# A change to a kernel

A Trainium2 kernel in raw Bass. Each change is traced through the code before it is run; then its result is given, and at the end why.

## The inputs

From the reference program:

~~~python
kernel_name = 'mk_flamingo_gated_d4_seqx_r4_757df6'
~~~

The reference program's inputs, by name, type and shape:

~~~text
x: float32 [4, 512, 512]
itok_BxS_13_99985: int32 [4, 512]
ctx_2048: float32 [4, 512, 512]
mask_BxS2_ik0: int32 [4, 512]
g_xattn: float32 [4]
g_ffn: float32 [4]
L0_ffn_W_up: float32 [2048, 512]
L0_ffn_W_gate: float32 [2048, 512]
L0_ffn_W_down: float32 [512, 2048]
L1_xattn_Wq: float32 [512, 512]
L1_xattn_bq: float32 [512]
L1_xattn_Wkv: float32 [512, 1024]
L1_xattn_bkv: float32 [1024]
L1_xattn_Wp: float32 [512, 512]
L1_xattn_bp: float32 [512]
L1_ffn_w_gate: float32 [2048, 512]
L1_ffn_w_up: float32 [2048, 512]
L1_ffn_w_down: float32 [512, 2048]
L1_ffn_ln_weight: float32 [2048]
L2_xattn_Wq: float32 [512, 512]
L2_xattn_bq: float32 [512]
L2_xattn_Wk: float32 [512, 512]
L2_xattn_bk: float32 [512]
L2_xattn_Wv: float32 [512, 512]
L2_xattn_bv: float32 [512]
L2_xattn_Wo: float32 [512, 512]
L2_xattn_bo: float32 [512]
L2_xattn_ln_gamma: float32 [512]
L2_xattn_ln_beta: float32 [512]
L2_xattn_residual_scale: float32 []
L2_ffn_w_fc: float32 [2048, 512]
L2_ffn_w_proj: float32 [512, 2048]
L3_ffn_weight: float32 [512, 512]
L3_ffn_bias: float32 [512]
~~~

## The kernel

This version passes the check below. Parts that the changes do not touch are left out, as marked.

~~~python
from collections import namedtuple
from contextlib import ExitStack, contextmanager
import concourse.bass as bass
from concourse import mybir
ALU = mybir.AluOpType
ACT = mybir.ActivationFunctionType
F32 = mybir.dt.float32
F16 = mybir.dt.float16
I32 = mybir.dt.int32
I16 = mybir.dt.int16
AX = mybir.AxisListType
RADD = bass.bass_isa.ReduceOp.add
RMAX = bass.bass_isa.ReduceOp.max
P = 128
D = 512
DC = D // P
N = 2048
T = N // P
B = 4
GT = 512
G = N // GT
TG = GT // P
F = 2048
FC = F // P
H = 16
HD = D // H
# ... lines 27 to 29 left out
ROUND = 12582912.0
# ... lines 31 to 35 left out
class Steps:
    def __init__(self, engine, sem):
        self.engine, self.sem, self.base, self.n = engine, sem, 0, 0
    def done(self, instruction):
        self.n += 1
        instruction.then_inc(self.sem, 1)
        self.engine.wait_ge(self.sem, self.base + self.n)
    def later(self, instruction):
        self.n += 1
        instruction.then_inc(self.sem, 1)
    def catch_up(self):
        self.engine.wait_ge(self.sem, self.base + self.n)
    @contextmanager
    def loop(self, count, per):
        base, n = self.base, self.n
        with self.engine.Fori(0, count) as i:
            self.base, self.n = base + n + i * per, 0
            yield i
            assert self.n == per, self.n
        self.base, self.n = base, n + count * per
@contextmanager
def stage(k, *names):
    k.blocks += 1
    sems = [k.nc.alloc_semaphore(f"{n}_{k.blocks}") for n in names]
    with ExitStack() as ctx:
        k.stages += 1
        class Stage(namedtuple("Semaphores", names)):
            pass
        s = Stage(*sems)
        s.sb = lambda name, shape, dt: ctx.enter_context(k.nc.sbuf_tensor(f"s{k.stages}_{name}", shape, dt))
        s.block = ctx.enter_context(k.nc.Block())
        yield s
    k.nc.clear_and_free_semaphores(sems)
    k.nc.all_engine_barrier()
@contextmanager
def memory(k):
    with ExitStack() as ctx:
        k.stages += 1
        yield lambda name, shape, dt: ctx.enter_context(k.nc.sbuf_tensor(f"m{k.stages}_{name}", shape, dt))
def cols(i, n):
    return slice(i * n, (i + 1) * n)
# ... lines 77 to 115 left out
    R = 4
# ... lines 117 to 273 left out
def ternary_weights(k, w, out, scale, floor, add):
    rows, width = w.shape
    R, C = rows // P, width // P
    count = float(rows * width)
    SLAB = 2048
    S = R * width // SLAB
    with stage(k, *(f"slab{j}_loaded" for j in range(S)), "vsteps", "sum_ready", "total_ready", "slab_ready", "turned", "copied") as s:
        loaded = s[:S]
# ... lines 282 to 288 left out
        sums = s.sb("sums", [P, 1], F32)
        half = s.sb("half", [P, 2], F32)
        blocks = [(r, c) for r in range(R) for c in range(C)]
        BANK = 8
# ... lines 293 to 417 left out
        rows, width = w.shape
# ... lines 419 to 438 left out
def quantised_heads(k, src, w, bias, scale, sq=None, ints=None, parts=None):
# ... lines 440 to 448 left out
        inv = s.sb("inv", [P, H], F32)
# ... lines 450 to 526 left out
def quantised_values(k, cT, w, bias, values, sv):
    with stage(k, "bias_loaded", "vsteps", "projected", "biased", "numbers_ready", "turned", "copied") as s:
# ... lines 529 to 531 left out
        inv = s.sb("inv", [P, DC], F32)
# ... lines 533 to 558 left out
        def _(act):
            act.wait_ge(s.bias_loaded, 16)
            for n in range(DC * G):
                o, g = n // G, n % G
                act.wait_ge(s.projected, n + 1)
                act.activation(vT[:, o, cols(g, GT)], k.ps[:, n % 4, :], ACT.Identity,
                               bias=bias_c[:, o:o + 1]).then_inc(s.biased, 1)
# ... lines 566 to 583 left out
def attention_quantised(k, qT, sq, kT, values, o):
    LN255 = 5.541263545158426
    HALF = N // 2
    R = 3
    NT = H * T
    HEADS = H // R * R
    assert T % R == H % R == 1 and (NT - 4) % (2 * R) == 0
    with stage(k, "loaded0", "loaded1", "loaded2", "padded", "scored", "shift_ready", "exp_ready", "vsteps", "psteps",
               "values_ready", "turned", "half0_copied", "half1_copied", "mixed", "evacuated") as s:
        loaded = (s.loaded0, s.loaded1, s.loaded2)
        qs = s.sb("qs", [P, R, N], F16)
        ks = s.sb("ks", [P, R, N], F16)
        prob = s.sb("prob", [P, R, N], I16)
        probT = s.sb("probT", [P, R, T, P], F16)
        hv = s.sb("hv", [P, R, T, HD], F16)
        top2 = s.sb("top2", [P, 2], F32)
        ntop = s.sb("ntop", [P, 1], F32)
        shift = s.sb("shift", [P, R], F32)
        z = s.sb("z", [P, 2, NT], F32)
        sums = s.sb("sums", [P, NT], F32)
# ... lines 604 to 620 left out
        def _(pool):
# ... lines 622 to 626 left out
            def head_values(head):
                if head >= R:
                    pool.wait_ge(s.mixed, T * (head - R + 1))
                pool.tensor_copy(hv[:, head % R, :, :], values[:, :, cols(head, HD)]).then_inc(s.values_ready, 1)
# ... lines 631 to 641 left out
        def _(pe):
            def score(u, half, hb, t):
                for m in range(2):
                    j = pe.matmul(pair(u, half)[:, m, :], qs[:, hb, bass.ds(t * P, P)],
                                  ks[:, hb, cols(2 * half + m, 512)], start=True, stop=True)
                j.then_inc(s.scored, 1)
# ... lines 648 to 652 left out
            def mix(n, u, hb):
                pe.wait_ge(s.half0_copied, n + 2)
                pe.wait_ge(s.half1_copied, n + 1)
                for m in range(T):
                    j = pe.matmul(output, probT[:, u, m, :], hv[:, hb, m, :],
                                  start=(m == 0), stop=(m == T - 1))
                j.then_inc(s.mixed, 1)
# ... lines 660 to 701 left out
        def _(act):
            act.preload_act_table(ACT.Exp)
            def exp(n, u, half):
                act.activation(prob[:, u, cols(half, HALF)], pair(u, half).rearrange("p m n -> p (m n)"), ACT.Exp,
                               bias=shift[:, u:u + 1], scale=sq[:, bass.ds(n, 1)],
                               accum_out=z[:, half, bass.ds(n, 1)]).then_inc(s.exp_ready, 1)
            def copy(n, u):
                act.wait_ge(s.turned, 2 * n + 2)
                act.activation(probT[:, u, 8:16, :].rearrange("p m n -> p (m n)"), turned(1, I16),
                               ACT.Copy).then_inc(s.half1_copied, 1)
# ... lines 712 to 725 left out
        def _(dve):
# ... lines 727 to 739 left out
            def copy(n, u):
                dve.wait_ge(s.turned, 2 * n + 1)
                dve.tensor_copy(probT[:, u, 0:8, :].rearrange("p m n -> p (m n)"), turned(0, I16)
                                ).then_inc(s.half0_copied, 1)
# ... lines 744 to 802 left out
def quantised_rows(k, out, step, floor):
    R = 4
    with stage(k, "vsteps", "stats_ready", "var_ready", "rstd_ready", "numbers_ready", "turned", "copied") as s:
# ... lines 806 to 810 left out
        inv = s.sb("inv", [P, R], F32)
# ... lines 812 to 851 left out
def bit_ffn(k, xT, step, w, scale, gate):
    FW = 512
    NF = F // FW
    with stage(k, "lnw_loaded", "power_ready", "vsteps", "scales_ready", "ug_ready", "silu_ready", "hid_ready", "square_ready",
# ... lines 856 to 861 left out
        shifted = s.sb("shifted", [P, F], F32)
# ... lines 863 to 874 left out
        inv = s.sb("inv", [P, 1], F32)
# ... lines 876 to 958 left out
        def _(dve):
# ... lines 960 to 968 left out
            def step_of(t, u, more):
# ... lines 970 to 974 left out
                for f in range(NF):
# ... lines 976 to 989 left out
                    if f >= 2:
# ... lines 991 to 993 left out
                        last = dve.tensor_scalar(numbers[:, u, half], shifted[:, half], ROUND, None, ALU.subtract)
# ... lines 995 to 1007 left out
def transposed_projection(k, src, wT, bias, parts):
    with stage(k, "bias_loaded", "projected", "biased", "hi_ready", "lo_ready") as s:
# ... lines 1010 to 1027 left out
        def _(act):
            act.wait_ge(s.bias_loaded, 16)
            with act.Fori(0, G) as g:
                for o in range(DC):
                    act.wait_ge(s.lo_ready, DC * g)
                    act.wait_ge(s.projected, DC * g + o + 1)
                    act.activation(rows[:, o, :], k.ps[:, o, :], ACT.Identity,
                                   bias=bias_c[:, o:o + 1]).then_inc(s.biased, 1)
# ... lines 1036 to 1075 left out
    for r, (lq, lk) in enumerate(STACK):
        sp.dma_start(qs[cols(r, HD), b, :], qT[cols(a, HD), lq, c, :]).then_inc(loaded[b], 16)
        sp.dma_start(ks[cols(r, HD), b, :], kT[cols(a, HD), lk, c, :]).then_inc(loaded[b], 16)
def load_stacks(sp, s, loaded, qs, ks, qT, kT, per_head):
    for head in range(H):
        load_stack(sp, s, loaded, qs, ks, qT, kT, per_head, head)
def attention_clipped(k, qT, kT, values):
    SCALE = float(HD) ** -0.5
    S = D
    KT = S // P
    with stage(k, "even_loaded", "odd_loaded", "mask_loaded", "mask_ready", "scored", "clipped", "exp_ready", "mixed", "vsteps",
               "values_ready", "ones_ready",
               "sums_ready", "num_ready", "inverted", "divided", "hi_ready", "lo_ready", "even_stored", "odd_stored") as s:
        loaded = (s.even_loaded, s.odd_loaded)
        stored = (s.even_stored, s.odd_stored)
        qs = s.sb("qs", [P, 2, N], F16)
        ks = s.sb("ks", [P, 2, N], F16)
        hv = s.sb("hv", [P, 2, T, 2 * HD], F32)
# ... lines 1094 to 1097 left out
        prob = s.sb("prob", [P, 2, KT, S], F32)
        num = s.sb("num", [P, 2, S], F32)
        sums = s.sb("sums", [P, 2, S], F32)
        inv = s.sb("inv", [P, 2, S], F32)
# ... lines 1102 to 1121 left out
        def _(pe):
            pe.nop().then_inc(s.mixed, 2)
            def item(head, a, b, following):
                n = B * head + b
                for t in range(KT):
                    pe.wait_ge(s.clipped, KT * n + t + 1)
                    if following is not None:
                        score(*following, t)
                    if t == 0:
                        pe.wait_ge(s.num_ready, n + 1)
                    pe.wait_ge(s.exp_ready, KT * n + t + 1)
                    j = pe.matmul(k.ps[0:2 * HD, 4 + b % 2, :], hv[:, a, b * KT + t, :], prob[:, b % 2, t, :],
                                  start=(t == 0), stop=(t == KT - 1))
                j.then_inc(s.mixed, 1)
            def score(a, b, t):
                pe.matmul(k.ps[:, t, :], ks[:, a, b * S + t * P:b * S + (t + 1) * P],
                          qs[:, a, b * S:(b + 1) * S], start=True, stop=True).then_inc(s.scored, 1)
# ... lines 1139 to 1153 left out
        def _(act):
# ... lines 1155 to 1157 left out
            def exps(n, b):
                for t in range(KT):
                    act.wait_ge(s.clipped, KT * n + t + 1)
                    act.activation(prob[:, b % 2, t, :], prob[:, b % 2, t, :], ACT.Exp,
                                   bias=mbias[:, b * KT + t:b * KT + t + 1],
                                   scale=mscale[:, b * KT + t:b * KT + t + 1]).then_inc(s.exp_ready, 1)
            def numerator(head, parity, b):
                if b == 0:
                    act.wait_ge(s.divided, head + 1)
                act.wait_ge(s.sums_ready, B * head + b + 1)
                act.activation(num[cols(b, HD), parity, :], k.ps[0:HD, 4 + b % 2, :], ACT.Copy
                               ).then_inc(s.num_ready, 1)
# ... lines 1170 to 1173 left out
            def one_head(head, parity, parts_free=None, last=False):
                for b in range(B):
                    numerator(head, parity, b)
                    if not last or b < 2:
                        exps(B * head + b + 2, (b + 2) % B)
                    if b == 1 and parts_free is not None:
                        hi(head - 2, parity, parts_free)
# ... lines 1181 to 1194 left out
        def _(pool):
# ... lines 1196 to 1198 left out
            def head_values(head):
                if head >= 2:
                    pool.wait_ge(s.mixed, B * (head - 1) + 2)
                pool.tensor_copy(hv[:, head % 2, :, 0:HD], values[:, :, head, :]).then_inc(s.values_ready, 1)
            def divide(head):
                pool.wait_ge(s.num_ready, B * (head + 1) + 2)
                pool.wait_ge(s.inverted, B * (head + 1))
                if head:
                    pool.wait_ge(s.lo_ready, head)
                pool.tensor_tensor(out[:], num[:, head % 2, :], inv[:, head % 2, :], ALU.mult).then_inc(s.divided, 1)
# ... lines 1209 to 1223 left out
        def _(dve):
# ... lines 1225 to 1233 left out
            def gather(n, b, parity):
                v.catch_up()
                dve.wait_ge(s.mixed, n + 3)
                dve.tensor_copy(sums[cols(b, HD), parity, :], k.ps[HD:2 * HD, 4 + b % 2, :]).then_inc(s.sums_ready, 1)
            def invert(quarter, parity):
                v.later(dve.reciprocal(inv[:, parity, cols(quarter, P)], sums[:, parity, cols(quarter, P)]))
# ... lines 1240 to 1271 left out
def project_normalise_add(k, src, wT, gate):
    R = 4
    with stage(k, "loaded", "scaled", "beta_added", "projected", "biased", "vsteps", "var_ready", "rstd_ready",
# ... lines 1275 to 1288 left out
        def _(sp):
            sp.dma_start(rs[:], k.i.L2_xattn_residual_scale.partition_broadcast(P)).then_inc(s.loaded, 16)
            sp.dma_start(bo[:], k.i.L2_xattn_bo.partition_broadcast(P)).then_inc(s.loaded, 16)
            sp.dma_start(gamma[:], k.i.L2_xattn_ln_gamma.partition_broadcast(P)).then_inc(s.loaded, 16)
            sp.dma_start(beta[:], k.i.L2_xattn_ln_beta.partition_broadcast(P)).then_inc(s.loaded, 16)
# ... lines 1294 to 1304 left out
        def _(act):
            act.wait_ge(s.loaded, 64)
            act.activation(gamma[:], gamma[:], ACT.Copy, scale=k.gate[:, gate:gate + 1]).then_inc(s.scaled, 1)
            act.activation(beta[:], beta[:], ACT.Copy, scale=k.gate[:, gate:gate + 1]).then_inc(s.scaled, 1)
        @s.block.gpsimd
        def _(pool):
            pool.memset(power[:], -0.5).then_inc(s.scaled, 1)
            pool.wait_ge(s.scaled, 3)
            for t in range(T):
                pool.tensor_tensor(k.x[:, t, :], k.x[:, t, :], beta[:], ALU.add).then_inc(s.beta_added, 1)
# ... lines 1315 to 1321 left out
        def _(dve):
            v = Steps(dve, s.vsteps)
            dve.wait_ge(s.loaded, 64)
            v.done(dve.tensor_scalar(rs[:], rs[:], 0.0, 0.3, ALU.max, ALU.min))
            v.done(dve.tensor_tensor(rs2[:], rs[:], rs[:], ALU.mult))
            for i in range(T // R):
                for u in range(R):
                    dve.wait_ge(s.projected, R * i + u + 1)
                    dve.tensor_tensor(delta[:, u, :], k.ps[:, u, :], bo[:], ALU.add).then_inc(s.biased, 1)
# ... lines 1331 to 1335 left out
                dve.tensor_scalar(var[:], mv[:, :, 1], rs2[:, 0:1], LN_EPS, ALU.mult, ALU.add).then_inc(s.var_ready, 1)
# ... lines 1337 to 1355 left out
def quantised_weights(k, w, out, scale, kind):
    rows, width = w.shape
    R, C = rows // P, width // P
    SLAB = 2048
    S = R * width // SLAB
    BANK = 8
    with stage(k, *(f"slab{j}_loaded" for j in range(S)), "vsteps", "max_ready", "total_ready", "slab_ready", "turned", "copied") as s:
        loaded = s[:S]
# ... lines 1364 to 1369 left out
        inv = s.sb("inv", [P, R], F32)
        blocks = [(r, c) for r in range(R) for c in range(C)]
        @s.block.sync
        def _(sp):
            for j in range(S):
                per = SLAB // width if width < SLAB else 1
                sp.dma_start(nat[:, cols(j, SLAB)].rearrange("p (r c) -> p r c", r=per),
                             w.rearrange("(r p) c -> p r c", p=P)[:, cols(j, per), :]).then_inc(loaded[j], 16)
# ... lines 1378 to 1383 left out
        def _(dve):
            v = Steps(dve, s.vsteps)
            if kind == "fp8":
                for j in range(S):
                    dve.wait_ge(loaded[j], 16)
                    v.done(dve.tensor_reduce(part[:, j:j + 1], nat[:, cols(j, SLAB)], AX.X, ALU.max,
                                             apply_absolute_value=True))
                dve.tensor_reduce(top[:], part[:], AX.X, ALU.max).then_inc(s.max_ready, 1)
                tensor_scale(k, v, dve, s, top, total[:], scale, inv[:, 0:1])
            else:
                for j in range(S):
                    dve.wait_ge(loaded[j], 16)
# ... lines 1396 to 1399 left out
            for j in range(S):
                y = nat[:, cols(j, SLAB)]
                if kind == "fp8":
                    v.done(dve.tensor_scalar(y, y, inv[:, 0:1], None, ALU.mult))
                    fp8_round(v, dve, y, bits[:])
                    dve.tensor_tensor(numbers[:, cols(j, SLAB)], y, bits[:], ALU.subtract).then_inc(s.slab_ready, 1)
                    v.catch_up()
                    dve.wait_ge(s.slab_ready, j + 1)
                else:
# ... lines 1409 to 1411 left out
                    dve.tensor_scalar(numbers[:], nat[:], ROUND, None, ALU.subtract).then_inc(s.slab_ready, 1)
        @s.block.tensor
        def _(pe):
            for b in range(0, len(blocks), BANK):
                pe.wait_ge(s.slab_ready, -(-(b + BANK) * P // SLAB))
                if b >= 4 * BANK:
                    pe.wait_ge(s.copied, b // BANK - 3)
# ... lines 1419 to 1422 left out
        def _(act):
            for b in range(0, len(blocks), BANK):
                act.wait_ge(s.turned, b // BANK + 1)
                r, c = blocks[b]
                bank = k.ps16[:, b // BANK % 4, :]
                if C >= BANK:
                    act.activation(out[:, c:c + BANK, cols(r, P)], bank.rearrange("p (c n) -> p c n", n=P),
                                   ACT.Copy).then_inc(s.copied, 1)
                else:
                    act.activation(out[:, :, r * P:(r + BANK // C) * P].rearrange("p c (r n) -> p r c n", n=P),
                                   bank.rearrange("p (r c n) -> p r c n", c=C, n=P),
                                   ACT.Copy).then_inc(s.copied, 1)
def fp8_rows(k, out, scale):
    R = 4
    with stage(k, "vsteps", "stats_ready", "var_ready", "rstd_ready", "max_ready", "total_ready", "numbers_ready",
# ... lines 1438 to 1445 left out
        inv = s.sb("inv", [P, 1], F32)
# ... lines 1447 to 1453 left out
        def _(dve):
# ... lines 1455 to 1461 left out
            dve.tensor_reduce(top[:], amax[:], AX.X, ALU.max).then_inc(s.max_ready, 1)
# ... lines 1463 to 1475 left out
        def _(pe):
            with pe.Fori(0, T // R) as i:
                for u in range(R):
                    pe.wait_ge(s.numbers_ready, R * i + u + 1)
                    pe.wait_ge(s.copied, R * i)
                    for c in range(DC):
                        j = pe.transpose(k.ps16[:, u, cols(c, P)], numbers[:, u, cols(c, P)], k.ident[:])
                    j.then_inc(s.turned, 1)
        @s.block.scalar
        def _(act):
            with act.Fori(0, T // R) as i:
                for u in range(R):
                    act.wait_ge(s.turned, R * i + u + 1)
                    act.activation(out[:, :, bass.ds((R * i + u) * P, P)],
                                   k.ps16[:, u, 0:D].rearrange("p (c n) -> p c n", c=DC),
                                   ACT.Copy).then_inc(s.copied, 1)
def fp8_ffn(k, xT, wfc, wproj, sx, sfc, sproj, gate):
    with stage(k, "vsteps", "first_ready", "first_used", "max_ready", "total_ready", "scale_ready", "root_ready",
# ... lines 1494 to 1496 left out
        tops = s.sb("tops", [P, G * FC], F32)
# ... lines 1498 to 1510 left out
        def _(pe):
            def up(g, n, bank):
                for c in range(DC):
                    i = pe.matmul(k.ps[:, bank, :], wfc[:, c, cols(n, P)], xT[:, c, bass.ds(g * GT, GT)],
# ... lines 1515 to 1550 left out
        def _(pool):
# ... lines 1552 to 1559 left out
            with pool.Fori(0, G) as g:
                for n in range(FC):
                    pool.wait_ge(s.hid_ready, FC * g + max(n - A + 1, 0))
                    pool.wait_ge(s.magic_ready, FC * g + n + 1)
                    pool.tensor_tensor(summed[:, n % A, :], y[:, n % A, :], bits[:, n % A, :],
                                       ALU.add).then_inc(s.sum_ready, 1)
        @s.block.vector
        def _(dve):
            v = Steps(dve, s.vsteps)
            with dve.Fori(0, G) as g:
                for n in range(FC):
                    dve.wait_ge(s.first_ready, FC * g + n + 1)
                    dve.tensor_reduce(tops[:, bass.ds(g * FC + n, 1)], k.ps[:, n % 8, :], AX.X,
                                      ALU.max).then_inc(s.first_used, 1)
            dve.wait_ge(s.first_used, G * FC)
            v.done(dve.tensor_reduce(top[:], tops[:], AX.X, ALU.max))
            dve.tensor_scalar(top[:], top[:], 0.0, None, ALU.max).then_inc(s.max_ready, 1)
            v.done(dve.tensor_tensor(sxw[:], sx, sfc, ALU.mult))
            v.done(dve.tensor_tensor(factor[:], sproj, k.gate[:, gate:gate + 1], ALU.mult))
            dve.wait_ge(s.total_ready, 1)
            v.done(dve.tensor_tensor(total[:], total[:], sxw[:], ALU.mult))
            v.done(dve.tensor_tensor(total[:], total[:], total[:], ALU.mult))
            dve.tensor_scalar(sh[:], total[:], 1.0 / 448.0, 1e-6, ALU.mult, ALU.max).then_inc(s.scale_ready, 1)
            dve.wait_ge(s.scale_ready, 1)
            v.done(dve.tensor_tensor(factor[:], factor[:], sh[:], ALU.mult))
            with v.loop(G, FC) as g:
                def magic(n):
                    dve.wait_ge(s.square_ready, FC * g + n + 1)
                    v.done(dve.tensor_scalar(bits[:, n % A, :].bitcast(I32), y[:, n % A, :].bitcast(I32), 0x7F800000,
                                             None, ALU.bitwise_and))
                    dve.tensor_scalar(bits[:, n % A, :], bits[:, n % A, :], 2.0 ** -6, 1.5 * 2.0 ** 20, ALU.max,
                                      ALU.mult).then_inc(s.magic_ready, 1)
                def finish(n):
                    dve.wait_ge(s.hid_used, FC * g + max(n - Q + 1, 0))
                    dve.wait_ge(s.sum_ready, FC * g + n + 1)
                    dve.tensor_tensor(hid[:, n % Q, :], summed[:, n % A, :], bits[:, n % A, :],
                                      ALU.subtract).then_inc(s.hid_ready, 1)
                for n in range(FC):
                    magic(n)
                    if n:
                        finish(n - 1)
                finish(FC - 1)
                dve.wait_ge(s.hid_used, FC * (g + 1))
                for t in range(TG):
                    x = k.x[:, TG * g + t, :]
                    dve.scalar_tensor_tensor(x, k.ps[:, YB + t, :], factor[:, 0:1], x, ALU.mult,
                                             ALU.add).then_inc(s.y_used, 1)
# ... lines 1607 to 1734 stand in the diff
        bias_bc = s.sb("bias_bc", [P, D], F32)
        ws_col = s.sb("ws_col", [P, DC, P], F32)
        ws_bc = s.sb("ws_bc", [P, D], F32)
        y = s.sb("y", [P, 4, D], F32)
        @s.block.sync
        def _(sp):
            sp.dma_start(bias_bc[:], bias.partition_broadcast(P)).then_inc(s.bias_loaded, 16)
            out = k.x_out.rearrange("(t p) d -> p t d", p=P)
            for t in range(0, T, 4):
                sp.wait_ge(s.x_ready, t + 4)
                sp.dma_start(out[:, t:t + 4, :], k.x[:, t:t + 4, :]).then_inc(s.stored, 16)
            sp.wait_ge(s.stored, 16 * T // 4)
        @s.block.tensor
        def _(pe):
            pe.wait_ge(s.spread, DC)
            for c in range(DC):
                j = pe.matmul(k.ps[:, 7, cols(c, P)], ws_col[:, c, :], k.ident32[:], start=True, stop=True)
            j.then_inc(s.scale_ready, 1)
            with pe.Fori(0, T // 4) as i:
                for u in range(4):
                    pe.wait_ge(s.scaled, 4 * i)
                    for c in range(DC):
                        j = pe.matmul(k.ps[:, u, :], xT[:, c, bass.ds((4 * i + u) * P, P)], w[:, c, :],
                                      start=(c == 0), stop=(c == DC - 1))
                    j.then_inc(s.projected, 1)
        @s.block.scalar
        def _(act):
            act.wait_ge(s.bias_loaded, 16)
            act.activation(bias_bc[:], bias_bc[:], ACT.Copy, scale=k.gate[:, gate:gate + 1]).then_inc(s.bias_scaled, 1)
        @s.block.gpsimd
        def _(pool):
            pool.wait_ge(s.bias_scaled, 1)
            for t in range(T):
                pool.tensor_tensor(k.x[:, t, :], k.x[:, t, :], bias_bc[:], ALU.add).then_inc(s.bias_added, 1)
        @s.block.vector
        def _(dve):
            for c in range(DC):
                dve.tensor_copy(ws_col[:, c, :], wscale[:, c:c + 1].broadcast_to([P, P])).then_inc(s.spread, 1)
            dve.wait_ge(s.scale_ready, 1)
            dve.tensor_scalar(ws_bc[:], k.ps[:, 7, :], k.gate[:, gate:gate + 1], None, ALU.mult).then_inc(s.spread, 1)
            dve.wait_ge(s.spread, DC + 1)
            with dve.Fori(0, T // 4) as i:
                for u in range(4):
# ... lines 1778 to 1780 left out
                    dve.scalar_tensor_tensor(y[:, u, :], k.ps[:, u, :], step[:, bass.ds(t, 1)], ws_bc[:], ALU.mult,
                                             ALU.mult).then_inc(s.scaled, 1)
                for u in range(4):
# ... lines 1784 to 1787 left out
                    dve.tensor_tensor(x, x, y[:, u, :], ALU.add).then_inc(s.x_ready, 1)
def store(k):
    with stage(k, "stored") as s:
# ... lines 1791 to 1794 left out
def scaled_gate(k, out, gate, scale):
    with stage(k, "unused") as s:
        @s.block.vector
        def _(dve):
            dve.tensor_tensor(out, k.gate[:, gate:gate + 1], scale, ALU.mult)
def gated_layers(nc, inputs, out, stages=8):
# ... lines 1801 to 1804 left out
    with ExitStack() as ctx:
        def sb(name, shape, dt):
            return ctx.enter_context(nc.sbuf_tensor(name, shape, dt))
# ... lines 1808 to 1810 left out
        k.gate = sb("gate", [P, 8], F32)
        k.ident32 = sb("ident32", [P, P], F32)
        k.ident = sb("ident", [P, P], F16)
        k.scale = sb("scale", [P, 8], F32)
        k.ps = ctx.enter_context(nc.psum_tensor("ps", [P, 8, 512], F32))
# ... lines 1816 to 1821 left out
def layer0_xattn(k):
    with memory(k) as sb:
        cT = sb("cT", [P, 2, DC, N], F16)
        hT = sb("hT", [P, 2, DC, N], F16)
# ... lines 1826 to 1828 left out
def layer0_ffn(k):
    with memory(k) as sb:
        w = Weights(up=sb("w_up", [P, DC, F], F16), gate=sb("w_gate", [P, DC, F], F16),
# ... lines 1832 to 1834 left out
        ternary_weights(k, k.i.L0_ffn_W_gate, w.gate, k.scale[:, 1:2], 0.0, 1e-8)
        ternary_weights(k, k.i.L0_ffn_W_down, w.down, k.scale[:, 2:3], 0.0, 1e-8)
        scaled_gate(k, factor[:], 4, k.scale[:, 2:3])
        hT = sb("hT", [P, 2, DC, N], F16)
        transposed_parts(k, hT)
        ternary_ffn(k, hT, w, k.scale, factor[:])
def layer1_xattn(k):
    with memory(k) as sb:
        qT = sb("qT", [P, DC, N], F16)
        kT = sb("kT", [P, 2, DC, N], F16)
# ... lines 1845 to 1847 left out
        scale = float(HD) ** -0.5
        with memory(k) as sb2:
            wkv = sb2("wkv", [P, 2, DC, 2 * D], F16)
            cT = sb2("cT", [P, 2, DC, N], F16)
            transposed_parts(k, cT, k.ctx_in)
            split_weights(k, k.i.L1_xattn_Wkv, wkv)
            quantised_heads(k, cT, wkv[:, :, :, 0:D], k.i.L1_xattn_bkv[0:D], 1.0, parts=kT)
            quantised_values(k, cT, wkv, k.i.L1_xattn_bkv[D:2 * D], values, sv)
        with memory(k) as sb2:
            wq = sb2("wq", [P, 2, DC, D], F16)
            hT = sb2("hT", [P, 2, DC, N], F16)
            split_weights(k, k.i.L1_xattn_Wq, wq)
            transposed_parts(k, hT)
            quantised_heads(k, hT, wq, k.i.L1_xattn_bq, scale, sq=sq[:].rearrange("p (h t) -> p t h", t=T), ints=qT)
        o = sb("o", [P, H, T, HD], F32)
        attention_quantised(k, qT, sq, kT, values, o)
        with memory(k) as sb2:
            wp = sb2("wp", [P, 2, DC, D], F16)
            oT = sb2("oT", [P, 2, DC, N], F16)
# ... lines 1867 to 1880 left out
def layer2_xattn(k):
    with memory(k) as sb:
        qT = sb("qT", [P, 2, DC, N], F16)
        kT = sb("kT", [P, 2, DC, N], F16)
# ... lines 1885 to 1898 left out
        transposed_parts(k, wT, k.i.L2_xattn_Wo, T=D // P)
# ... lines 1900 to 1909 left out
def layer3_xattn(k):
    with memory(k) as sb:
        qT = sb("qT", [P, 2, DC, N], F16)
        kT = sb("kT", [P, 2, DC, N], F16)
        ctx = sb("ctx", [P, T, D], F32)
# ... lines 1915 to 1947 left out
~~~

## The check

Each version is built for the chip and then run in the instruction-level simulator with its race detector on. The run must end, and the outputs must be finite and agree with the reference within bounds. A version can fail by a data race, a semaphore race, a deadlock, NaN or inf, wrong values, a read of memory that it has not written, or a refusal by the build. The simulator fills memory that was never written with NaN and refuses most reads of bytes that still belong to an earlier tile.

## Change 1, to the kernel above

~~~diff
--- before.py
+++ after.py
@@ -1607,128 +1607,287 @@
 def attention_causal(k, qT, kT, ctx, gate):
     SCALE = float(HD) ** -0.5
     MASKED = -10000.0 / SCALE
+    ONE = 1024.0
     S = D
     KT = S // P
-    with stage(k, "even_loaded", "odd_loaded", "ctx_loaded", "mask_steps", "scored", "shift_ready", "exp_ready",
-               "turned", "copied", "mixed", "vsteps", "added") as s:
-        loaded = (s.even_loaded, s.odd_loaded)
-        qs = s.sb("qs", [P, 2, N], F16)
-        ks = s.sb("ks", [P, 2, N], F16)
-        above = s.sb("above", [P, P], F16)
-        prob = s.sb("prob", [P, KT, S], F32)
-        probT = s.sb("probT", [P, 2, KT, P], F32)
-        ntop = s.sb("ntop", [P, KT], F32)
-        shift = s.sb("shift", [P, KT], F32)
-        z = s.sb("z", [P, 2, KT], F32)
-        rz = s.sb("rz", [P, KT], F32)
-        out = s.sb("out", [P, KT, HD], F32)
+    R = 4
+    ROWS = 3 * HD
+    START = (0, 512, 896, 1152)
+    with stage(k, "loaded0", "loaded1", "loaded2", "loaded3", "shifted0", "shifted1", "shifted2", "shifted3",
+               "ctx_loaded", "consts_ready", "top_scored", "top_read", "hi_ready", "shift_ready", "shift_turned",
+               "shift_copied", "scored", "exp_ready", "mixed", "values_ready", "sums_ready", "num_ready", "inverted",
+               "divided", "out_turned", "added") as s:
+        loaded = s[0:4]
+        shifted = s[4:8]
+        qs = s.sb("qs", [P, R, N], F16)
+        ks = s.sb("ks", [P, R, N], F16)
+        hv = s.sb("hv", [P, 2, T, 2 * HD], F32)
+        later = s.sb("later", [P, P], F16)
+        laterT = s.sb("laterT", [P, P], F16)
+        prob = s.sb("prob", [P, 2, 1280], F32)
+        ntop = s.sb("ntop", [P, 2, KT], F32)
+        shift = s.sb("shift", [P, 2, 2, KT], F16)
+        shiftT = s.sb("shiftT", [2 * KT, B, P], F16)
+        num = s.sb("num", [P, 2, S], F32)
+        sums = s.sb("sums", [P, 2, S], F32)
+        inv = s.sb("inv", [P, 2, S], F32)
+        out = s.sb("out", [P, S], F32)
+        top_at = [k.ps[:, 0, 0:P], k.ps[:, 0, P:3 * P], k.ps[:, 1, 0:3 * P], k.ps[:, 2, 0:4 * P]]
+        at = [k.ps[:, 3, 0:4 * P], k.ps[:, 4, 0:3 * P], k.ps[:, 5, 0:2 * P], k.ps[:, 5, 2 * P:3 * P]]
+        mixed_at, turned_at = k.ps[:, 6, :], k.ps[:, 7, :]
         @s.block.sync
         def _(sp):
+            def load(head):
+                c, a, r = head // 4, head % 4, head % R
+                if head >= R:
+                    sp.wait_ge(s.scored, 3 * B * (head - R + 1))
+                for m, (lq, lk) in enumerate(((0, 0), (1, 0), (0, 1))):
+                    sp.dma_start(qs[cols(m, HD), r, :], qT[cols(a, HD), lq, c, :]).then_inc(loaded[r], 16)
+                    sp.dma_start(ks[cols(m, HD), r, :], kT[cols(a, HD), lk, c, :]).then_inc(loaded[r], 16)
+            load(0)
             sp.dma_start(ctx[:], k.ctx_in.rearrange("(t p) d -> p t d", p=P)).then_inc(s.ctx_loaded, 16)
-            load_stacks(sp, s, loaded, qs, ks, qT, kT, B * KT)
+            load(1)
+            load(2)
+            sp.wait_ge(s.consts_ready, 6)
+            for head in range(H):
+                for b in range(B):
+                    sp.wait_ge(s.shift_copied, B * head + b + 1)
+                    for l in range(2):
+                        sp.dma_start(qs[ROWS + l:ROWS + l + 1, head % R, b * S:(b + 1) * S],
+                                     shiftT[cols(l, KT), b, :]).then_inc(shifted[b], 16)
+                if head + 3 < H:
+                    load(head + 3)
         @s.block.gpsimd
         def _(pool):
-            pool.memset(above[:], 0.0).then_inc(s.mask_steps, 1)
-            pool.wait_ge(s.mask_steps, 1)
-            pool.affine_select(out=above[:], in_=above[:], compare_op=ALU.is_ge, fill=MASKED, base=0,
-                               pattern=[[-1, P]], channel_multiplier=1).then_inc(s.mask_steps, 1)
+            pool.memset(later[:], 0.0).then_inc(s.consts_ready, 1)
+            pool.memset(laterT[:], 0.0).then_inc(s.consts_ready, 1)
+            pool.memset(hv[:, :, :, HD:2 * HD], 1.0).then_inc(s.consts_ready, 1)
+            pool.wait_ge(s.consts_ready, 3)
+            pool.memset(qs[ROWS:P, :, :], 0.0).then_inc(s.consts_ready, 1)
+            pool.wait_ge(s.consts_ready, 4)
+            pool.memset(ks[ROWS:P, :, :], 0.0).then_inc(s.consts_ready, 1)
+            pool.wait_ge(s.consts_ready, 5)
+            pool.memset(ks[ROWS:ROWS + 2, :, :], ONE).then_inc(s.consts_ready, 1)
+            pool.wait_ge(s.consts_ready, 6)
+            pool.affine_select(out=later[:], in_=later[:], compare_op=ALU.is_ge, fill=MASKED, base=0,
+                               pattern=[[-1, P]], channel_multiplier=1).then_inc(s.consts_ready, 1)
+            pool.affine_select(out=laterT[:], in_=laterT[:], compare_op=ALU.is_ge, fill=MASKED, base=0,
+                               pattern=[[1, P]], channel_multiplier=-1).then_inc(s.consts_ready, 1)
+            pool.nop().then_inc(s.divided, 2)
+            def head_values(head):
+                if head >= 2:
+                    pool.wait_ge(s.mixed, B * (head - 1) + 2)
+                pool.tensor_copy(hv[:, head % 2, :, 0:HD], ctx[:, :, cols(head, HD)]).then_inc(s.values_ready, 1)
+            def divide(head):
+                pool.wait_ge(s.num_ready, B * (head + 1) + 1)
+                pool.wait_ge(s.inverted, B * (head + 1))
+                if head:
+                    pool.wait_ge(s.out_turned, head)
+                pool.tensor_tensor(out[:], num[:, head % 2, :], inv[:, head % 2, :], ALU.mult).then_inc(s.divided, 1)
+            pool.wait_ge(s.ctx_loaded, 16)
+            head_values(0)
+            head_values(1)
+            for head in range(1, H):
+                if head < H - 1:
+                    head_values(head + 1)
+                divide(head - 1)
+            divide(H - 1)
         @s.block.tensor
         def _(pe):
-            pe.nop().then_inc(s.turned, KT)
-            def score(a, b, q):
-                W = (q + 1) * P
-                pe.matmul(k.ps[:, q, 0:W], qs[:, a, b * S + q * P:b * S + (q + 1) * P], ks[:, a, b * S:b * S + W],
-                          start=True, stop=False)
-                pe.matmul(k.ps[:, q, q * P:W], k.ident[:], above[:], start=False, stop=True).then_inc(s.scored, 1)
-            def item(h, b, nxt, bank):
-                n = B * h + b
+            pe.nop().then_inc(s.mixed, 2)
+            def score_for_top(n, r, b):
                 for q in range(KT):
-                    pe.wait_ge(s.exp_ready, KT * n + q + 1)
-                    if nxt is not None:
-                        score(*nxt, q)
-                    pe.wait_ge(s.copied, KT * n + (1 if q == 3 else 0))
-                    for t in range(q + 1):
-                        j = pe.transpose(k.ps[:, 4 + q % 3, cols(t, P)], prob[:, q, cols(t, P)], k.ident32[:])
-                    j.then_inc(s.turned, 1)
+                    if q != 1:
+                        pe.wait_ge(s.top_read, 3 * n + max(q - 1, 0) + 1)
+                    W = (q + 1) * P
+                    pe.matmul(top_at[q], qs[0:ROWS, r, b * S + q * P:b * S + W], ks[0:ROWS, r, b * S:b * S + W],
+                              start=True, stop=False)
+                    j = pe.matmul(top_at[q][:, q * P:W], k.ident[:], later[:], start=False, stop=True)
                     if q:
-                        mix(h, b, q - 1, n)
-                mix(h, b, KT - 1, n)
-            def mix(h, b, q, n):
-                if q == 0:
-                    pe.wait_ge(s.added, n - 1 if b > 1 else B * h)
-                pe.wait_ge(s.copied, KT * n + q + 1)
-                for t in range(q + 1):
-                    j = pe.matmul(k.ps[:, 7, (b % 2 * KT + q) * HD:(b % 2 * KT + q + 1) * HD], probT[:, q % 2, t, :],
-                                  ctx[:, b * KT + t, bass.ds(h * HD, HD)], start=(t == 0), stop=(t == q))
+                        j.then_inc(s.top_scored, 1)
+            def turn_shift(n, b, bank_free):
+                pe.wait_ge(s.shift_ready, n + 1)
+                pe.wait_ge(s.added, bank_free)
+                pe.transpose(turned_at.bitcast(F16)[0:2 * KT, 0:P], shift[:, b % 2, :, :].rearrange("p l q -> p (l q)"),
+                             k.ident[:]).then_inc(s.shift_turned, 1)
+            def score(n, r, b, head):
+                pe.wait_ge(shifted[b], 32 * (head + 2))
+                for t in range(KT):
+                    if t != 3:
+                        pe.wait_ge(s.exp_ready, 3 * n + t + 1)
+                    keys = slice(b * S + t * P, b * S + (t + 1) * P)
+                    pe.matmul(at[t], ks[:, r, keys], qs[:, r, b * S + t * P:(b + 1) * S], start=True, stop=False)
+                    j = pe.matmul(at[t][:, 0:P], k.ident[:], laterT[:], start=False, stop=True)
+                    if t != 2:
+                        j.then_inc(s.scored, 1)
+            def mix(n, a, b):
+                pe.wait_ge(s.num_ready, n + 1)
+                for t in range(KT):
+                    if t != 3:
+                        pe.wait_ge(s.exp_ready, 3 * n + t + 4)
+                    j = pe.matmul(mixed_at[0:2 * HD, t * P:S], hv[:, a, b * KT + t, :],
+                                  prob[:, b % 2, START[t]:START[t] + S - t * P], start=(t == 0), stop=(t == KT - 1))
                 j.then_inc(s.mixed, 1)
-            def heads(hp, last):
-                for a in range(2):
-                    for b in range(B):
-                        if b < B - 1:
-                            nxt = (a, b + 1)
-                        elif last and a == 1:
-                            nxt = None
-                        else:
-                            pe.wait_ge(loaded[1 - a], 128 * (hp + a) + 128)
-                            nxt = (1 - a, 0)
-                        item(2 * hp + a, b, nxt, 0)
-            pe.wait_ge(s.mask_steps, 2)
-            pe.wait_ge(s.ctx_loaded, 16)
-            pe.wait_ge(s.even_loaded, 128)
-            for q in range(KT):
-                score(0, 0, q)
-            with pe.Fori(0, H // 2 - 1) as hp:
-                heads(hp, False)
-            heads(H // 2 - 1, True)
+            def turn_output(head):
+                pe.wait_ge(s.divided, head + 3)
+                for q in range(KT):
+                    j = pe.transpose(turned_at[:, cols(q, P)], out[:, cols(q, P)], k.ident32[:])
+                j.then_inc(s.out_turned, 1)
+            def one_head(head, r, loads, finish, last=False):
+                pe.wait_ge(s.values_ready, head + 1)
+                for b in range(B):
+                    n = B * head + b
+                    if finish and b == 2:
+                        pe.wait_ge(s.shift_copied, n + 4 if not last else B * H)
+                        turn_output(head - 2)
+                    if not last:
+                        if b == 0:
+                            pe.wait_ge(loaded[(r + 1) % R], loads)
+                        score_for_top(n + B, (r + 1) % R, b)
+                    if b < B - 1:
+                        score(n + 1, r, b + 1, head)
+                    elif not last:
+                        score(n + 1, (r + 1) % R, 0, head + 1)
+                    mix(n, r % 2, b)
+                    if not last:
+                        turn_shift(n + B, b, (head - 1 + (b >= 2) if finish else 1))
+            pe.wait_ge(s.consts_ready, 8)
+            pe.wait_ge(loaded[0], 96)
+            for b in range(B):
+                score_for_top(b, 0, b)
+                turn_shift(b, b, 1)
+            score(0, 0, 0, 0)
+            one_head(0, 0, 96, False)
+            one_head(1, 1, 96, False)
+            with pe.Fori(0, H // R - 1) as c:
+                for a in range(R):
+                    one_head(R * c + 2 + a, (2 + a) % R, 96 * (c + 1 + (a + 3) // R), True)
+            one_head(H - 2, 2, 96 * (H // R), True)
+            one_head(H - 1, 3, None, True, last=True)
+            pe.wait_ge(s.added, H - 1)
+            turn_output(H - 2)
+            pe.wait_ge(s.added, H)
+            turn_output(H - 1)
         @s.block.scalar
         def _(act):
             act.preload_act_table(ACT.Exp)
-            with act.Fori(0, H) as h:
+            for b in range(B):
+                act.nop().then_inc(shifted[b], 32)
+            act.nop().then_inc(s.num_ready, 1)
+            act.nop().then_inc(s.exp_ready, 3)
+            def copy_shift(n, b, head):
+                act.wait_ge(shifted[b], 32 * (head + 1))
+                act.wait_ge(s.shift_turned, n + 1)
+                act.activation(shiftT[:, b, :], turned_at.bitcast(F16)[0:2 * KT, 0:P], ACT.Copy
+                               ).then_inc(s.shift_copied, 1)
+            def exps(n, b):
+                act.wait_ge(s.mixed, n + 1)
+                for j in range(3):
+                    width = (4 - j) * P if j < 2 else 3 * P
+                    act.wait_ge(s.scored, 3 * n + j + 1)
+                    act.activation(prob[:, b % 2, START[j]:START[j] + width], k.ps[:, 3 + j, 0:width], ACT.Exp,
+                                   scale=SCALE).then_inc(s.exp_ready, 1)
+            def numerator(n, b, parity, head):
+                if b == 0:
+                    act.wait_ge(s.divided, head + 1)
+                act.wait_ge(s.sums_ready, n + 1)
+                act.activation(num[cols(b, HD), parity, :], mixed_at[0:HD, :], ACT.Copy).then_inc(s.num_ready, 1)
+            def one_head(head, parity, first=False, last=False):
                 for b in range(B):
-                    for q in range(KT):
-                        n = KT * (B * h + b) + q
-                        W = (q + 1) * P
-                        act.wait_ge(s.turned, n + 1)
-                        act.wait_ge(s.shift_ready, n + 1)
-                        act.activation(prob[:, q, 0:W], k.ps[:, q, 0:W], ACT.Exp, bias=shift[:, q:q + 1], scale=SCALE,
-                                       accum_out=z[:, b % 2, q:q + 1]).then_inc(s.exp_ready, 1)
+                    n = B * head + b
+                    if b:
+                        numerator(n - 1, b - 1, parity, head)
+                    elif not first:
+                        numerator(n - 1, B - 1, 1 - parity, head - 1)
+                    if not last or b < B - 1:
+                        exps(n + 1, (b + 1) % B)
+                    if not last:
+                        copy_shift(n + B, b, head + 1)
+            for b in range(B):
+                copy_shift(b, b, 0)
+            exps(0, 0)
+            one_head(0, 0, first=True)
+            one_head(1, 1)
+            with act.Fori(0, H // 2 - 2) as i:
+                for a in range(2):
+                    one_head(2 * i + 2 + a, a)
+            one_head(H - 2, 0)
+            one_head(H - 1, 1, last=True)
+            numerator(B * H - 1, B - 1, 1, H - 1)
         @s.block.vector
         def _(dve):
-            v = Steps(dve, s.vsteps)
-            def maximum(n, q):
-                dve.wait_ge(s.scored, KT * n + q + 1)
-                v.done(dve.tensor_reduce(ntop[:, q:q + 1], k.ps[:, q, 0:(q + 1) * P], AX.X, ALU.max, negate=True))
-                dve.tensor_scalar(shift[:, q:q + 1], ntop[:, q:q + 1], SCALE, None, ALU.mult).then_inc(s.shift_ready, 1)
-            def copy(n, q):
-                dve.wait_ge(s.turned, KT * n + q + 1 + KT)
-                dve.wait_ge(s.mixed, KT * n + max(q - 1, 0))
-                dve.tensor_copy(probT[:, q % 2, 0:q + 1, :],
-                                k.ps[:, 4 + q % 3, 0:(q + 1) * P].rearrange("p (t n) -> p t n", n=P)
-                                ).then_inc(s.copied, 1)
-            def finish(h, b, n):
+            v = Steps(dve, s.inverted)
+            def tops(n, b):
+                u = b % 2
+                for q in range(KT):
+                    if q != 0:
+                        dve.wait_ge(s.top_scored, 3 * n + q)
+                    else:
+                        dve.wait_ge(s.top_scored, 3 * n + 1)
+                    j = dve.tensor_reduce(ntop[:, u, q:q + 1], top_at[q], AX.X, ALU.max, negate=True)
+                    if q:
+                        j.then_inc(s.top_read, 1)
+                dve.wait_ge(s.top_read, 3 * n + 6)
+                dve.tensor_scalar(shift[:, u, 0, :], ntop[:, u, :], 1.0 / ONE, None, ALU.mult).then_inc(s.hi_ready, 1)
+                dve.wait_ge(s.hi_ready, n + 1)
+                dve.scalar_tensor_tensor(shift[:, u, 1, :], ntop[:, u, :], 1.0 / ONE, shift[:, u, 0, :], ALU.mult,
+                                         ALU.subtract).then_inc(s.shift_ready, 1)
+            def gather(n, b, parity):
+                dve.wait_ge(s.mixed, n + 3)
+                dve.tensor_copy(sums[cols(b, HD), parity, :], mixed_at[HD:2 * HD, :]).then_inc(s.sums_ready, 1)
+            def invert(quarter, parity):
+                v.later(dve.reciprocal(inv[:, parity, cols(quarter, P)], sums[:, parity, cols(quarter, P)]))
+            def gather_and_invert(n, b, parity, head):
                 v.catch_up()
-                dve.wait_ge(s.exp_ready, KT * n + KT)
-                v.done(dve.reciprocal(rz[:], z[:, b % 2, :]))
-                v.done(dve.tensor_scalar(rz[:], rz[:], k.gate[:, gate:gate + 1], None, ALU.mult))
-                dve.wait_ge(s.mixed, KT * n + KT)
-                v.done(dve.tensor_tensor(out[:], k.ps[:, 7, b % 2 * KT * HD:(b % 2 + 1) * KT * HD].rearrange(
-                    "p (q d) -> p q d", d=HD), rz[:].unsqueeze(2).broadcast_to([P, KT, HD]), ALU.mult))
-                x = k.x[:, b * KT:(b + 1) * KT, bass.ds(h * HD, HD)]
-                dve.tensor_tensor(x, x, out[:], ALU.add).then_inc(s.added, 1)
-                dve.wait_ge(s.added, n + 1)
-            def head(h, last):
+                gather(n, b, parity)
+                dve.wait_ge(s.sums_ready, n + 1)
+                dve.wait_ge(s.divided, head)
+                invert(b, 1 - parity)
+            def add(head):
+                dve.wait_ge(s.out_turned, head + 1)
+                for q in range(KT):
+                    x = k.x[:, q:T:KT, bass.ds(head * HD, HD)]
+                    j = dve.scalar_tensor_tensor(x, turned_at[:, cols(q, P)].rearrange("p (b d) -> p b d", b=B),
+                                                 k.gate[:, gate:gate + 1], x, ALU.mult, ALU.add)
+                j.then_inc(s.added, 1)
+            def one_head(head, parity, last=False):
                 for b in range(B):
-                    n = B * h + b
-                    for q in range(KT):
-                        if not (last and b == B - 1):
-                            maximum(n + 1, q)
-                        copy(n, q)
-                    finish(h, b, n)
-            for q in range(KT):
-                maximum(0, q)
-            with v.loop(H - 1, B * (KT + 3)) as h:
-                head(h, False)
-            head(H - 1, True)
+                    n = B * head + b
+                    if b:
+                        gather_and_invert(n - 1, b - 1, parity, head)
+                    else:
+                        gather_and_invert(n - 1, B - 1, 1 - parity, head - 1)
+                    if b == 2:
+                        add(head - 2)
+                    if not last:
+                        tops(n + B, b)
+            dve.nop().then_inc(s.top_read, 3)
+            dve.nop().then_inc(s.added, 1)
+            for b in range(B):
+                tops(b, b)
+            for b in range(B):
+                if b:
+                    gather(b - 1, b - 1, 0)
+                tops(B + b, b)
+            for b in range(B):
+                n = B + b
+                if b:
+                    gather_and_invert(n - 1, b - 1, 1, 1)
+                else:
+                    gather(n - 1, B - 1, 0)
+                tops(n + B, b)
+            with v.loop(H // 2 - 2, 2 * B) as i:
+                for a in range(2):
+                    one_head(2 * i + 2 + a, a)
+            one_head(H - 2, 0)
+            one_head(H - 1, 1, last=True)
+            gather_and_invert(B * H - 1, B - 1, 1, H - 1)
+            add(H - 2)
+            dve.wait_ge(s.sums_ready, B * H)
+            dve.wait_ge(s.divided, H)
+            for b in range(B):
+                invert(b, 1)
+            add(H - 1)
 def int8_linear(k, xT, step, w, wscale, bias, gate):
     with stage(k, "bias_loaded", "bias_scaled", "bias_added", "spread", "scale_ready", "projected", "scaled",
                "x_ready", "stored") as s:
~~~

### Trace

1. The diff has one hunk, `attention_causal`, rewritten part by part.
 - Constants and stage: `ONE`, `R=4`, `ROWS=96`, `START`; new semaphores `shifted0..3`, `shift_turned`, `shift_copied`, `num_ready` and others. New SBUF: `qs`/`ks` with 4 slots, `hv`, `later`, `laterT`, `prob`, `shift`, `shiftT`, `num`, `sums`, `inv`, `out`. PSUM: `top_at` on banks 0-2, `at` on 3-5, `mixed_at` on 6, `turned_at` on 7.
 - SP: `load(head)`, then small DMAs from `shiftT` into `qs` rows 96 and 97.
 - Pool: memsets, masks, `head_values`, `divide`.
 - PE: `score_for_top`, `turn_shift`, `score`, `mix`, `turn_output`.
 - ACT: `copy_shift`, `exps`, `numerator`.
 - DVE: `tops`, `gather`, `invert`, `add`.

2. Are the constant rows written before use? Pool counts 1, 2, 3, then waits at 3, 4, 5 and 6 in turn around `qs[96:128]=0`, `ks[96:128]=0` and `ks[96:98]=1024`. The two selects make 8. SP waits 6 before writing rows 96 and 97, and PE waits 8. `load` touches rows 0..95 only. This closes.

3. Masks. `later[p,j]` keeps p-j>=0 (query row, key column). `laterT` keeps j-p>=0 (key row, query column). MASKED is about -56569, which fits fp16. The shift rows add 1024*(hi+lo), about -max. Any rounding of the shift reaches numerator and sum alike and cancels. The arithmetic holds.

4. Widths. `at[0..3]` hold 512, 384, 256 and 128 columns. The third exp reads bank 5 columns 0:384 into `prob` 896..1280, matching START 896 and 1152. The `start=True` of t=3 clears bank 5's written-bits after at[2]'s group has finished; per the Trainium skill's PSUM page only bits are cleared, so at[2] survives. Bank 0 with top_at[0] and top_at[1] is the same case.

5. Top banks. `top_read` starts at 3 from the DVE nop, and DVE adds 3 per item. For item n PE waits 3n+1 at q=0, which is item n-1's q=1 read; 3n+2 at q=2; 3n+3 at q=3. DVE's q=0 read waits 3n+1 of `top_scored`, raised by q=1's last matmul, so PE has left bank 0. For n=0 the waits are 1, 2, 3, met by the nop. This closes.

6. `shift[:, b%2]` is overwritten by `tops(n)`, which needs `score_for_top(n)` complete. PE issues `turn_shift(n-2)` before that, and the tensor engine page states that MATMULs complete in program order. Ordered.

7. Bank 7 in the steady state. Writer: `pe.transpose(turned_at.bitcast(F16)[0:2 * KT, 0:P], ...)`. Reader: ACT's `act.activation(shiftT[:, b, :], turned_at.bitcast(F16)[0:2 * KT, 0:P], ACT.Copy)`. Before the next transpose, is the copy finished? `turn_shift` waits only for `shift_ready` and `added`. In `one_head`, `mix(n)` stands between them and waits `num_ready >= n+1`. With the initial 1, that means `numerator(n-1)` is done. ACT issues it after `copy_shift(n-1+B)`, and ACT is strict FIFO. At n=5, `num_ready>=6` implies `numerator(4)`, hence `copy_shift(8)`, before `turn_shift(9)`. At n=0, `mix(0)` waits `exp_ready>=6`, so `exps(0)` is done, and that follows `copy_shift(3)`. The loop body closes.

8. Bank 7 in the PE prologue:
 `for b in range(B): score_for_top(b, 0, b); turn_shift(b, b, 1)`.
 There is no `mix` here. Trip b=0: PE waits `shift_ready>=1` and `added>=1`, transposes, and `shift_turned` becomes 1. Trip b=1: `score_for_top(1)` waits `top_read` 4, 5, 6, all raised by DVE. `turn_shift(1)` waits `shift_ready>=2` (DVE) and `added>=1` (the DVE nop), then writes the same partitions 0..7 and columns 0..127 of bank 7.

9. Could the ACT copy of item 0 be ordered through another engine? ACT's `copy_shift(0)` waits `shifted[0]>=32` (its own nop) and `shift_turned>=1`, then reads bank 7 and raises `shift_copied`. The prologue's readers of ACT's signals: SP waits on `shift_copied`, but PE waits on SP only through `loaded[0]>=96`, passed before this point. DVE's `tops(0..3)` waits on `top_scored`, `top_read` and `hi_ready`, none of which ACT raises. `added>=1` comes from DVE's nop. No chain leads from `copy_shift(0)` to `turn_shift(1)`. The first PE wait with ACT's DMA path behind it is in `score(0,...)`, `shifted[0]>=64`, after all four transposes.

10. So PE's second transpose and ACT's first copy touch the same bytes, unordered. The same holds for items 2 and 3. If ACT is late, for instance behind its Exp table preload, item 0 receives item 1's shifts. The PSUM page also makes overlapping accesses by two engines in one bank and quadrant a collision. The eight intervening matmuls and DVE's reductions only make time, not order.

11. Output use of bank 7. `turn_output(h-2)` at b=2 waits `shift_copied>=n+4`; with n=4h+2 that is 4h+6, covering `copy_shift(4h+5)`. Its next transposes wait `added` h+1, after `add(h-2)`. On PE an explicit `shift_copied` wait exists only here. This place is safe.

12. Bank 6. `mix(n)` waits `numerator(n-1)`, which waits `sums_ready` n, so `gather` and `numerator` are serial and precede the overwrite. Banks 3-5: `score(n)` waits `exp_ready` 3n+t+1, i.e. exp j=t of item n-1. `prob[b%2]`: `exps(n)` waits `mixed>=n+1`, which is mix(n-2). All close.

13. Deadlock check. DVE: `tops(0..3)`, `tops(4)`, then `gather(0)` after mix(0). PE's first `score` needs SP's shift DMAs, which need `copy_shift(0)` and constants only. `load(4)` needs `scored` 12, all of head 0. Loop count: 4 inverts per head, 8 per trip, equals `2 * B`. No cycle appears.

14. Build check. The shift DMA pairs a [1,512] destination with a [4,128] source of equal count and order; the Trainium skill does not say whether the builder accepts that, and no printed line decides it. The fp16 transpose output is even and unit-step.

15. Ranking: the prologue's missing order on bank 7 exists on every schedule and is met before the first score. The shape of the shift DMA is only a doubt. Forecast: a data race between `turn_shift(1)` and `copy_shift(0)`.

Verdict before the run: it fails with a data race (chance of passing: 13 in 100).

### Result

The version failed with a data race.

~~~text
PsumBankConflict: PSUM bank conflict (core 0): PE WRITE(ps) and the earlier Activation READ(ps) both use PSUM bank 7, partitions 0-31, and nothing orders them: the earlier instruction is Activation instruction #2013 and engine PE is only synchronized with Activation instructions through #2012.
Prior Instruction I-18260 : ACT Activation wait:S[shift_turned_44]>=1 out=[dt.float16@s55_shiftT_set:[[512, 8], [1, 128]]] in=[dt.float16@ps_set+7168:[[8192, 8], [1, 128]], 0, 1, 0] func=ActivationFunctionType.Copy  update:S[shift_copied_44]++1
Current Instruction I-16682 :  PE Matmult wait:S[added_44]>=1 out=[dt.float16@ps_set+7168:[[8192, 8], [1, 128]]] in=[dt.float16@ident_set:[[128, 128], [1, 128]], dt.float16@s55_shift_set+8:[[16, 128], [1, 8]]] start_tensor_calc=True stop_tensor_calc=True is_transpose=True tile_size=(128, 32) tile_position=(0, 0)  update:S[shift_turned_44]++1
~~~

## Trying a fix

Steps 8 to 10 found it: the PE write from `shift_set+8` with `added_44>=1` is `turn_shift(1, 1, 1)`, and Activation #2013, writing `shiftT_set` at offset 0, is `copy_shift(0, 0, 0)`. The prologue must supply a wait on `shift_copied` before each later transpose.

~~~diff
--- before.py
+++ after.py
@@ -1756,4 +1756,6 @@
             for b in range(B):
                 score_for_top(b, 0, b)
+                if b:
+                    pe.wait_ge(s.shift_copied, b)
                 turn_shift(b, b, 1)
             score(0, 0, 0, 0)
~~~

Count b of `shift_copied` means `copy_shift(b-1)` has read bank 7 before `turn_shift(b)` writes it. The next increment needs that transpose, so it cannot race with the wait. ACT needs only its nops and `shift_turned` there, so no cycle arises. `turn_shift(4)` stays covered by `exp_ready>=6` in `mix(0)`. The remaining risk is a later fault this early stop hid, in the shift DMAs or the final values. Chance of passing: 82 in 100.

The patched version passed the check.

The run confirms that `pe.wait_ge(s.shift_copied, b)` in the prologue suffices, and no hidden fault followed; the patched version was not run on a chip. It cures the fault: bank 7 is rewritten only after the copy. `score_for_top(b, 0, b)` still precedes the wait. The loop body needs no such mend.

## Why change 1 failed

The rule is in the Trainium skill's PSUM page: two engines on one bank and quadrant must be ordered. Before the change each transpose waited for `copied`, so PE had heard of the copy out of a bank before refilling it. A chip can be harmed, since a late ACT would read item 1's shifts, or an overlap can raise `PSUM_COLLISION` and corrupt the read. How often the timing would allow that was not measured.

The trace in hindsight. The forecast was right, and by the true cause. Steps 8 and 9 decided it, by listing the prologue's waits. Step 11 has a false sentence: it says "Its next transposes wait `added` h+1"; `head - 1 + (b >= 2)` gives h at b=2, and `added` after `add(h-2)` is 1 + (h-1) = h, so the place is still ordered. The doubt in step 14 about the [1,512] and [4,128] DMA is settled: the build accepted it, and the patched version keeps it and passes. Step 7's steady-state chain recounts correctly. No step rested on left-out lines.

To carry over. When a PSUM bank is shared by a producer and a copying engine, check the prologue separately from the loop. A wait that orders bank reuse only through a later stage, here `mix`, is absent where that stage has not yet been issued.
